# A change to a kernel

A Trainium2 kernel in raw Bass. Each change is traced through the code before it is run; then its result is given, and at the end why.

## The inputs

From the reference program:

~~~python
kernel_name = 'mk_prb_d2_jaxref_r4_862a79'
~~~

The reference program's inputs, by name, type and shape:

~~~text
L0_attn_x: float32 [2, 2048, 256]
L0_attn_Wqa: float32 [256, 64]
L0_attn_Wqb: float32 [64, 256]
L0_attn_Wkva: float32 [256, 32]
L0_attn_Wkvb: float32 [32, 128]
L0_attn_Wout: float32 [256, 256]
L0_attn_bout: float32 [256]
L0_ffn_Wg: float32 [256, 8]
L0_ffn_W_in: float32 [8, 256, 1024]
L0_ffn_W_out: float32 [8, 512, 256]
L1_attn_key_param: float32 [1, 32, 256]
L1_attn_Wq: float32 [256, 256]
L1_attn_bq: float32 [256]
L1_attn_Wk: float32 [256, 256]
L1_attn_bk: float32 [256]
L1_attn_Wv: float32 [256, 256]
L1_attn_bv: float32 [256]
L1_attn_Wo: float32 [256, 256]
L1_attn_bo: float32 [256]
L1_ffn_gate_w: float32 [8, 256]
L1_ffn_lb_bias: float32 [8]
L1_ffn_expert_gate_w: float32 [8, 128, 256]
L1_ffn_expert_up_w: float32 [8, 128, 256]
L1_ffn_expert_down_w: float32 [8, 256, 128]
L1_ffn_shared_gate_w: float32 [256, 256]
L1_ffn_shared_up_w: float32 [256, 256]
L1_ffn_shared_down_w: float32 [256, 256]
~~~

## The kernel

This version passes the check below. Parts that the changes do not touch are left out, as marked.

~~~python
from contextlib import ExitStack
import concourse.bass as bass
from concourse import mybir
F32 = mybir.dt.float32
F32R = mybir.dt.float32r
BF16 = mybir.dt.bfloat16
U32 = mybir.dt.uint32
ALU = mybir.AluOpType
ACT = mybir.ActivationFunctionType
AX = mybir.AxisListType
P = 128
B, S, E = 2, 2048, 256
NT = B * S
TILES = NT // P
EC = E // P
CH = 512
NCH = NT // CH
TPC = CH // P
H, KVH, D = 16, 4, 16
QL, KVL = 64, 32
NX, TOPK, F = 8, 2, 512
CAP = -(-TOPK * NT * 5 // (NX * 4))
SLOTS = NX * CAP
# ... lines 24 to 26 left out
LAT = QL + KVL
COMB = LAT + NX
NEG = -1.0e30
PARTS = 3
VW = 32
RUNS = ((0, 3), (3, 2), (5, 1))
STACK = 6 * D
HP = 2
HPAIRS = B * H // HP
TERMS = ((0, 0), (0, 1), (1, 0))
NQ = S // CH
QT = S // P
HEADS = B * H
def stack(d, q, k, n):
    head, cols = n % (H // HP) * HP, bass.ds(n // (H // HP) * S, S)
    for r, (g, m) in enumerate(RUNS):
        rows = slice(g * D, (g + m) * D)
        for h in range(HP):
            yield q[rows, h], d["q_parts"][0:m, bass.ds(head * D + h * D, D), cols].rearrange("a p n -> a p n")
        yield k[rows, :], d["k_parts"][r:r + 1, bass.ds(head // (H // KVH) * D, D), cols].to_broadcast([m, D, S])
def head_values(d, n):
    return d["v"][bass.ds(n // (H // HP) * NQ, NQ), bass.ds(n % (H // HP) // 2, 1)].rearrange("c o p n -> p (c o) n")
class Steps:
    def __init__(self, eng, sem):
        self.eng, self.sem, self.n = eng, sem, 0
# ... lines 52 to 56 left out
def latents(nc, d, s):
    with ExitStack() as ctx:
        def sb(name, shape, dt=F32):
            return ctx.enter_context(nc.sbuf_tensor(name, shape, dt))
        def pb(name, shape, dt=F32):
            return ctx.enter_context(nc.psum_tensor(name, shape, dt))
        def sem(name):
            return ctx.enter_context(nc.semaphore("lat_" + name))
# ... lines 65 to 73 left out
        cos = sb("cos", [P, S])
        sin = sb("sin", [P, S])
# ... lines 76 to 82 left out
        xn = [sb(f"xn{u}", [P, TPC, E]) for u in range(2)]
        xnT = [sb(f"xnT{u}", [P, EC, CH]) for u in range(2)]
        comb = [sb(f"comb{u}", [COMB, CH]) for u in range(2)]
        by_cos = [sb(f"by_cos{k}", [P, CH]) for k in range(3)]
        by_sin = [sb(f"by_sin{k}", [P, CH]) for k in range(3)]
        rot = [sb(f"rot{k}", [P, CH]) for k in range(3)]
        rest = [sb(f"rest{k}", [P, CH]) for k in range(3)]
        parts = [sb(f"parts{k}", [P, PARTS, CH], BF16) for k in range(3)]
        vtok = [sb(f"vtok{u}", [P, KVH, TPC, VW]) for u in range(2)]
        pT = pb("pT", [P, EC, CH])
        pC = pb("pC", [COMB, CH])
        pR = [pb(f"pR{m}", [P, 2, CH]) for m in range(2)]
# ... lines 95 to 125 left out
        ROUNDS = NCH // 2
        x_rows = d["x"].rearrange("b (c t p) e -> (b c) p t e", t=TPC, p=P)
        xn_rows = d["xn"].rearrange("(c t p) e -> c p t e", t=TPC, p=P)
        def one(ap, c):
            return ap[bass.ds(c, 1)].rearrange("o p t e -> (o p) t e")
        def rounds(eng, chunk):
            with eng.Fori(0, ROUNDS - 2) as j:
                for u in range(2):
                    chunk(2 * j + u, u, 4)
            for c in range(NCH - 4, NCH):
                chunk(c, c % 2, NCH - 1 - c)
        def rows_of(k):
            return P if k < 2 else KVH * D
        block = ctx.enter_context(nc.Block())
        @block.sync
        def _(sp):
# ... lines 142 to 151 left out
            def xn_store(c, u, load):
                sp.wait_ge(xn_ready, 4 * c + 4)
                if load:
                    sp.dma_start(x[u][:], one(x_rows, c + 2)).then_inc(x_in[u], 16)
                sp.dma_start(one(xn_rows, c), xn[u][:]).then_inc(xn_out[u], 16)
            def chunk(c, u, behind):
                if behind >= 2:
                    xn_store(c + 2, u, behind == 4)
                sp.wait_ge(vl_ready, 2 * c + 4)
                sp.dma_start(d["v"][bass.ds(c, 1)].rearrange("o h p n -> p (o h) n"),
                             vtok[u][:].rearrange("p h t n -> p h (t n)")).then_inc(v_out[u], 16)
                for k in range(PAIRS):
                    sp.wait_ge(low_ready, PAIRS * c + k + 1)
# ... lines 165 to 179 stand in the diff
            for u in range(2):
                sp.wait_ge(xn_out[u], 16 * (ROUNDS + 1))
                sp.wait_ge(v_out[u], 16 * (ROUNDS + 1))
            for k in range(PAIRS):
                sp.wait_ge(parts_out[k], 16 * (NCH + 1))
        @block.gpsimd
        def _(pool):
            def turned(c, k):
                pool.wait_ge(pair_used, 2 * (PAIRS * c + k) + 6)
                rows = rows_of(k)
                pool.tensor_tensor(rot[k][0:rows], by_cos[k][0:rows], by_sin[k][0:rows], ALU.add).then_inc(rot_ready, 1)
            def left(c, k):
                pool.wait_ge(high_ready, PAIRS * c + k + 1)
                rows = rows_of(k)
                pool.tensor_tensor(rest[k][0:rows], rot[k][0:rows], parts[k][0:rows, 0],
# ... lines 195 to 203 left out
        def _(act):
# ... lines 205 to 234 left out
            for dst, src in (
# ... lines 236 to 240 left out
            ):
                act.dma_start(dst, src).then_inc(weights_in, 16)
# ... lines 243 to 248 left out
            for dst, src in (
# ... lines 250 to 252 left out
            ):
                act.copy(dst, src).then_inc(swapped, 1)
# ... lines 255 to 259 left out
        def _(pe):
            def turn(c, u):
                pe.wait_ge(xn_ready, 4 * c + 4)
                pe.wait_ge(xnT_ready, 2 * c + 2)
                if not isinstance(c, int) or c:
                    pe.wait_ge(vl_ready, 2 * c)
                for t in range(TPC):
                    for k in range(EC):
                        ins = pe.transpose(pT[:, k, t * P:(t + 1) * P], xn[u][:, t, k * P:(k + 1) * P], ident[:])
# ... lines 269 to 275 left out
            def pair(c, u, k):
                n, m = PAIRS * c + k, (PAIRS * u + k) % 2
                pe.wait_ge(pair_used, 2 * n + 2)
                for a in range(2):
                    w = (wqb, wqb_swap)[a][:, k * P:(k + 1) * P] if k < 2 else (wk, wk_swap)[a][QL:LAT]
                    rows = slice(0, QL) if k < 2 else slice(QL, LAT)
                    ins = pe.matmul(pR[m][0:rows_of(k), a], w, comb[u][rows, :], start=True, stop=True)
# ... lines 283 to 312 left out
        def _(dve):
# ... lines 314 to 324 left out
            def normalise(c, u, x_loads):
# ... lines 326 to 329 left out
                for t in range(TPC):
                    dve.tensor_scalar(xn[u][:, t], x[u][:, t], mean_var[:, t, 0:1], rstd[:, t:t + 1],
                                      ALU.subtract, ALU.mult).then_inc(xn_ready, 1)
            def products(c, u, k):
                n, m = PAIRS * c + k, (PAIRS * u + k) % 2
                rows = rows_of(k)
                at = bass.ds(c % NQ * CH, CH)
                dve.wait_ge(pair_made, n + 1)
                dve.tensor_tensor(by_cos[k][0:rows], pR[m][0:rows, 0], cos[0:rows, at], ALU.mult).then_inc(pair_used, 1)
                dve.tensor_tensor(by_sin[k][0:rows], pR[m][0:rows, 1], sin[0:rows, at], ALU.mult).then_inc(pair_used, 1)
# ... lines 340 to 375 left out
def attention(nc, d, s):
    with ExitStack() as ctx:
        def sb(name, shape, dt=F32):
            return ctx.enter_context(nc.sbuf_tensor("at_" + name, shape, dt))
        def pb(name, shape, dt=F32):
            return ctx.enter_context(nc.psum_tensor("at_" + name, shape, dt))
# ... lines 382 to 396 stand in the diff
        junk = [sb(f"junk{i}", [P, CH], BF16) for i in range(4)]
        piece_max = sb("piece_max", [P, HP, QT, NQ])
        neg_max = sb("neg_max", [P, HP, QT])
        neg_rest = sb("neg_rest", [P, HP, QT])
        max_parts = sb("max_parts", [P, 2, HP, MR, HALF_T], BF16)
        max_rows = [sb(f"max_rows{i}", [HP * MR * HALF_T, P], BF16) for i in range(2)]
        wt = [sb(f"wt{i}", [P, CH]) for i in range(NE_)]
        raw = [sb(f"raw{i}", [P, CH]) for i in range(2)]
        xrow = [[sb(f"xrow{i}{k}", [P, E]) for k in range(2)] for i in range(2)]
        KT = TOPK * TILES
# ... lines 407 to 415 left out
        zeros = scratch(E)
        logits, gates = s["logits"], s["gates"]
        iota, below, ones = scratch(NX), scratch(P), scratch(KT)
# ... lines 419 to 427 left out
        loc, within, drop, slot, slot_low, slot_put, kept = (scratch(KT) for _ in range(7))
        FAR = float(1 << 20)
        pA = [pb(f"A{i}", [P, CH]) for i in range(NA)]
        pB = [pb(f"B{i}", [P, CH]) for i in range(NB)]
        pO = [pb(f"O{i}", [P, CH]) for i in range(2)]
        def pX_of(j):
            return pO[j % 2][:].rearrange("p (t n) -> p t n", t=TPC)
        def pM_of(b):
            return pA[b][0:HP * MR * HALF_T, 0:P // 2].bitcast(BF16)
# ... lines 437 to 443 stand in the diff
        exp_ready = sem("exp_ready")
        counted = sem("counted")
        counted_kept = sem("counted_kept")
        max_in = [sem(f"max_in{i}") for i in range(2)]
        a_made = sem("a_made")
        a_used = sem("a_used")
        max_step = sem("max_step")
        b_made = sem("b_made")
        wt_ready = sem("wt_ready")
        hidden = sem("hidden")
        wt_used = sem("wt_used")
# ... lines 455 to 457 left out
        xrow_in = [sem(f"xrow_in{i}") for i in range(2)]
        put = [sem(f"put{i}") for i in range(2)]
        A = [(i, 512 * m, min(512, P * (i + 1) - 512 * m)) for i in range(QT) for m in range(i // 4 + 1)]
        Bp = [(j, kt, max(0, kt - 4 * j) * P) for j in range(NQ) for kt in range(4 * j + 4)]
        NPC = len(A)
        assert len(Bp) == NPC
        HALF = sum(1 for a in A if a[0] < HALF_T)
        END = [sum(1 for b in Bp if b[0] <= j) for j in range(NQ)]
# ... lines 466 to 469 left out
        COUNT_AT = 12
        SHIFTS, CHOSEN, SLOTS_READY = 67, 71, 90
        BLANKS = SLOTS // P // 8
        PER_A = HP * NPC + 4
        PER_B = HP * NPC
# ... lines 475 to 481 stand in the diff
        def wait(eng, sm, v):
            if not isinstance(v, int) or v > 0:
                eng.wait_ge(sm, v)
        def pB_of(p, h, u):
            return pB[(HP * p + h + 2 * u) % NB]
        block = ctx.enter_context(nc.Block())
# ... lines 488 to 551 stand in the diff
                N = PER_B * n + HP * p + h
                block_ = wt[(HP * p + h) % NE_][:, q0:q0 + P]
                pool.wait_ge(wt_ready, N + 1)
                pool.affine_select(block_, block_, [[1, P]], ALU.is_ge, 0.0, base=0,
                                   channel_multiplier=-1).then_inc(hidden, 1)
            fetch(0)
            fetch(1)
            for n in range(HPAIRS):
                for p in range(NPC):
# ... lines 561 to 572 left out
                    elif n >= 4:
                        if p == END[1]:
                            dispatch(n)
                        if p == END[2] and n + 2 < HPAIRS:
# ... lines 577 to 580 left out
            for i in range(2):
                pool.wait_ge(put[i], 16 * 2 * TOPK * (HPAIRS // 2))
        @block.scalar
        def _(act):
            def raw_copy(n, j):
                G = NQ * n + j
                act.wait_ge(wt_used, PER_B * n + HP * END[j])
                wait(act, oT_made, G - 1)
                act.copy(raw[j % 2][:], pO[j % 2][:]).then_inc(o_ready, 1)
            def round_(n, u, first):
                for p in range(NPC):
                    j, kt, q0 = Bp[p]
                    for h in range(HP):
                        N = PER_B * n + HP * p + h
                        act.wait_ge(b_made, N + 1)
                        wait(act, wt_used, N - NE_ + 1)
                        act.activation(wt[(HP * p + h) % NE_][:, q0:CH], pB_of(p, h, u)[:, q0:CH], ACT.Exp,
                                       scale=D ** -0.5).then_inc(wt_ready, 1)
                    for jj in range(NQ):
                        late = jj == NQ - 1
                        if late and first:
# ... lines 602 to 608 stand in the diff
            round_(0, 0, True)
            act.wait_ge(route_step, SHIFTS)
            act.activation(shifted, shifted, ACT.Exp).then_inc(exp_ready, 1)
            act.activation(top_shift, top_shift, ACT.Exp).then_inc(exp_ready, 1)
            round_(1, 1, False)
            with act.Fori(1, HPAIRS // 2) as j:
                for u in range(2):
                    round_(2 * j + u, u, False)
# ... lines 617 to 631 stand in the diff
                wait(pe, a_used, N - NA + 1)
                pe.transpose(pM_of(b), max_parts[:, half].rearrange("p h a t -> p (h a t)"),
                             identb[:]).then_inc(a_made, 2)
# ... lines 635 to 649 stand in the diff
                if Bp[p4][1] == 0:
                    wait(pe, o_kept, NQ * n + j - 1)
                for p in range(p4, p4 + VG):
                    kt, q0 = Bp[p][1:]
                    for h in range(HP):
                        rows = slice(VW * (2 * h + kt % 2), VW * (2 * h + kt % 2 + 1))
                        late = kt == 1 and q0 > 0
# ... lines 657 to 663 stand in the diff
                G = NQ * n + j
                pe.wait_ge(o_ready, G + 1)
                for t in range(TPC):
                    ins = pe.transpose(pX_of(j)[:, t, :], raw[j % 2][:, t * P:(t + 1) * P], ident[:])
                ins.then_inc(oT_made, 1)
            def counts(n):
                slot = a_slot(COUNT_AT, HP - 1)
# ... lines 671 to 677 stand in the diff
                for p in range(NPC):
                    for h in range(HP):
# ... lines 680 to 686 stand in the diff
                            max_turn(n, 1, PER_A * (n + 1) + M1_SLOT, M1_SLOT % NA)
                        elif h == HP - 1 and p == M1_AT:
                            max_turn(n, 1, PER_A * (n + 1) + NA - 1, 0)
                        if h == HP - 1 and p == M0_AT and ahead:
                            max_turn(n + 1, 0, PER_A * (n + 1) + M0_SLOT, M0_SLOT % NA)
                        piece_b(n, u, p, h)
# ... lines 693 to 717 stand in the diff
            dve.memset(blank[:], 0.0).then_inc(filled, 1)
            dve.memset(piece_max[:], NEG).then_inc(filled, 1)
            dve.tensor_copy(identb[:], ident[:]).then_inc(filled, 1)
            dve.wait_ge(filled, 3)
            dve.wait_ge(consts_in, 16)
            def over_experts(ap):
                return ap.unsqueeze(len(ap.shape)).to_broadcast(list(ap.shape) + [NX])
            def choose(p):
# ... lines 726 to 747 left out
                elif p == 36:
                    dve.tensor_copy(belowb, below).then_inc(filled, 1)
            def place(p):
                if p == COUNT_AT:
                    slot_ = a_slot(COUNT_AT, HP - 1)
                    dve.wait_ge(counted, 2)
                    dve.tensor_copy(tile_before, pA[(slot_ + 1) % NA][:]).then_inc(counted_kept, 1)
                    dve.tensor_copy(tile_count, pA[(slot_ + 2) % NA][:]).then_inc(counted_kept, 1)
# ... lines 756 to 762 stand in the diff
                    dve.wait_ge(route_step, 79)
                    dve.tensor_tensor(run_count, run_count, tile_count, ALU.subtract).then_inc(route_step, 1)
                elif p == 22:
                    dve.wait_ge(route_step, 80)
                    dve.tensor_tensor(tile_before, run_count, tile_before, ALU.add).then_inc(route_step, 1)
# ... lines 768 to 773 left out
                elif p == 25:
# ... lines 775 to 777 left out
                    dve.scalar_tensor_tensor(slot, expert.rearrange("p k t -> p (k t)"), float(CAP), loc,
                                             ALU.mult, ALU.add).then_inc(route_step, 1)
                elif p == 27:
                    dve.wait_ge(route_step, 86)
                    dve.tensor_scalar(slot_low, slot, float(SLOTS - 1), None, ALU.min).then_inc(route_step, 1)
                    dve.tensor_tensor(slot_put, slot, drop, ALU.add).then_inc(route_step, 1)
# ... lines 784 to 814 left out
            def maximum(n, p, h):
                i, k0, w = A[p]
                slot = a_slot(p, h)
                diagonal = k0 + w == P * (i + 1)
                if diagonal:
                    wait(dve, a_used, PER_A * n + slot - 3)
                dve.wait_ge(a_made, PER_A * n + slot + 1)
                top = piece_max[:, h, i, k0 // CH:k0 // CH + 1]
                if diagonal:
                    ins = dve.tensor_tensor_reduce(junk[(HP * i + h) % 4][:, 0:w], pA[slot % NA][:, 0:w], hide[:, CH - w:CH], 1.0, NEG,
                                                   ALU.add, ALU.max, accum_out=top)
                else:
                    ins = dve.tensor_reduce(top, pA[slot % NA][:, 0:w], AX.X, ALU.max)
                ins.then_inc(a_used, 1)
            def max_copy(n, half, N, b):
                dve.wait_ge(a_made, N + 2)
                wait(dve, max_in[half], 32 * n)
                dve.tensor_copy(max_rows[half][:], pM_of(b)).then_inc(a_used, 2)
            def cut_max(n, half, step):
                t = slice(half * HALF_T, (half + 1) * HALF_T)
                base = CUTS * (2 * n + half)
                if step:
                    dve.wait_ge(max_step, base + step)
                if step == 0:
                    dve.wait_ge(a_used, PER_A * n + a_slot((HALF, NPC)[half] - 1, HP - 1) + 1)
                    ins = dve.tensor_reduce(neg_max[:, :, t], piece_max[:, :, t], AX.X, ALU.max, negate=True)
                elif step == 1:
                    ins = dve.tensor_copy(max_parts[:, half, :, 0], neg_max[:, :, t])
                elif step == 2:
                    ins = dve.tensor_tensor(neg_rest[:, :, t], neg_max[:, :, t], max_parts[:, half, :, 0], ALU.subtract)
                elif step == 3:
                    ins = dve.tensor_copy(max_parts[:, half, :, 1], neg_rest[:, :, t])
                else:
                    ins = dve.tensor_tensor(max_parts[:, half, :, 2], neg_rest[:, :, t], max_parts[:, half, :, 1],
                                            ALU.subtract)
                ins.then_inc(max_step, 1)
            def keep(n, j):
                dve.wait_ge(oT_made, NQ * n + j + 1)
                dst = attn[:, n // (H // HP) * QT + j * TPC:n // (H // HP) * QT + (j + 1) * TPC,
                           n % (H // HP) * HP:n % (H // HP) * HP + HP, :]
                src = pX_of(j).rearrange("p t (h a n) -> p t h n a", h=HP, n=VW)[:, :, :, 0:D + 1, :]
                dve.tensor_reduce(dst, src, AX.X, ALU.add).then_inc(o_kept, 1)
            CUT_1 = {k: k for k in range(CUTS)}
            CUT_0 = {HALF + k: k for k in range(CUTS)}
            def round_(n, ahead):
                for p in range(NPC):
                    if ahead:
                        for h in range(HP):
                            maximum(n + 1, p, h)
                    if n == 0:
                        choose(p)
                    elif n == 1:
                        place(p)
                    for jj in range(NQ):
                        late = jj == NQ - 1
                        if p == (END[jj] + LAG + VG) % NPC and not (late and n == 0):
                            keep(n - late, jj)
                    if p in CUT_1:
                        cut_max(n, 1, CUT_1[p])
                    if p == M1_AT and ahead:
                        max_copy(n, 1, PER_A * (n + 1) + M1_SLOT, M1_SLOT % NA)
                    elif p == M1_AT:
                        max_copy(n, 1, PER_A * (n + 1), 0)
                    if ahead and p in CUT_0:
                        cut_max(n + 1, 0, CUT_0[p])
                    if ahead and p == M0_AT:
                        max_copy(n + 1, 0, PER_A * (n + 1) + M0_SLOT, M0_SLOT % NA)
            for p in range(NPC):
                for h in range(HP):
                    maximum(0, p, h)
                if p == M1_AT:
                    dve.wait_ge(a_used, M1_SLOT)
# ... lines 887 to 894 left out
def layer1_weights(nc, d, s):
    with ExitStack() as ctx:
        def sb(name, shape, dt=F32):
            return ctx.enter_context(nc.sbuf_tensor("lw_" + name, shape, dt))
        def pb(name, shape, dt=F32):
            return ctx.enter_context(nc.psum_tensor("lw_" + name, shape, dt))
        def sem(name):
            return ctx.enter_context(nc.semaphore("lw_" + name))
# ... lines 903 to 919 left out
        zeros = sb("zeros", [P, P])
# ... lines 921 to 952 left out
        def _(sp):
# ... lines 954 to 959 left out
            ):
                sp.dma_start(dst, src, allow_slow_non_contiguous=True).then_inc(small_in, 16)
# ... lines 962 to 1038 left out
        def _(pool):
            for g in range(NQ):
                rows = slice(32 * g, 32 * g + NX)
# ... lines 1042 to 1074 left out
            st.did(dve.tensor_tensor(s["values"][:], values4[:].rearrange("p (g n) -> p g n", g=4),
                                     diag_v[:].rearrange("p a n -> p (a n)").unsqueeze(1).to_broadcast([P, 4, 4 * D]),
                                     ALU.mult))
# ... lines 1078 to 1090 left out
def experts(nc, d, s):
    with ExitStack() as ctx:
        def sb(name, shape, dt=F32):
            return ctx.enter_context(nc.sbuf_tensor("ex_" + name, shape, dt))
        def pb(name, shape, dt=F32):
            return ctx.enter_context(nc.psum_tensor("ex_" + name, shape, dt))
        def sem(name):
            return ctx.enter_context(nc.semaphore("ex_" + name))
# ... lines 1099 to 1138 left out
        def wait(eng, sm, v):
            if not isinstance(v, int) or v > 0:
                eng.wait_ge(sm, v)
# ... lines 1142 to 1162 left out
        def _(sp):
# ... lines 1164 to 1167 left out
            def rows(m, i):
                wait(sp, xT_made, m - 1)
                sp.dma_start(x[i][:], one(rows_in, m)).then_inc(x_loaded[i], 16)
            def round_(j, more):
                for i in range(PAIR):
                    m = PAIR * j + i
                    if i < PAIR - 2 or more:
                        rows(m + 2, i % 2)
                    if i % PER == 0 and (i < PER or more):
                        weights(2 * j + i // PER + 1)
# ... lines 1178 to 1184 left out
        def _(pe):
# ... lines 1186 to 1210 left out
            def round_(j, first, last):
                for i in range(PAIR):
                    m, w, b = PAIR * j + i, i // PER, i % 2
                    if i % PER == 0:
                        pe.wait_ge(w_low, CUTS * (2 * j + w) + CUTS_IN)
                    pe.wait_ge(xT_low, m + 1)
                    for f in range(FC):
                        hidden(m, b, w, f)
                        if f == 0 and not (last and i == PAIR - 1):
                            turn(m + 1, 1 - b)
                        if f == 1 and not (first and i == 0):
                            if i % PER == 1:
                                pe.wait_ge(w_low, CUTS * (2 * j + w + 1))
                            output(m - 1, 1 - b, (i - 1) % PAIR // PER)
# ... lines 1225 to 1239 left out
        def _(act):
# ... lines 1241 to 1261 left out
            def round_(j, first, last):
                for i in range(PAIR):
                    m, b = PAIR * j + i, i % 2
                    for f in range(FC):
                        gelus(m, f)
                        if f == 0 and not (last and i == PAIR - 1):
                            xT_copy(m + 1, 1 - b)
                        if f:
                            high(m, b, f - 1)
                        if f == 1 and not (first and i == 0):
                            keep(m - 1, 1 - b)
                        if f == 2 and not (first and i == 0):
                            store(m - 1, 1 - b)
                        if f == 2:
                            cuts(cut, j, i, last)
                    high(m, b, FC - 1)
# ... lines 1278 to 1289 left out
        def _(dve):
# ... lines 1291 to 1297 left out
            def round_(j, first, last):
                for i in range(PAIR):
                    m, b = PAIR * j + i, i % 2
                    for f in range(FC):
                        dve.wait_ge(act_ready, FC * m + f + 1)
                        if f == 0:
                            wait(dve, y_made, m - 1)
                        dve.tensor_tensor(h[b][:, f, :], act_a[f][:], pH[f][:, 1, :], ALU.mult).then_inc(h_ready, 1)
                        if f == 0 and not (last and i == PAIR - 1):
                            xT_rest(m + 1, 1 - b)
                        if f == 2:
                            cuts(cut, j, i, last)
# ... lines 1310 to 1316 left out
def mixing(nc, d, s):
    with ExitStack() as ctx:
        def sb(name, shape, dt=F32):
            return ctx.enter_context(nc.sbuf_tensor("mx_" + name, shape, dt))
        def pb(name, shape, dt=F32):
            return ctx.enter_context(nc.psum_tensor("mx_" + name, shape, dt))
        def sem(name):
            return ctx.enter_context(nc.semaphore("mx_" + name))
# ... lines 1325 to 1344 left out
        xn = [sb(f"xn{u}", [P, 2, E]) for u in range(2)]
        xnT = [sb(f"xnT{u}", [P, EC, 2 * P]) for u in range(2)]
        pA = [pb(f"A{u}", [P, EC, 2 * P]) for u in range(2)]
# ... lines 1348 to 1373 left out
        def wait(eng, sm, v):
            if not isinstance(v, int) or v > 0:
                eng.wait_ge(sm, v)
# ... lines 1377 to 1395 left out
        def _(pool):
            def tile(t, u):
# ... lines 1398 to 1402 left out
                for k in range(TOPK):
                    for w in range(2):
                        pool.indirect_dma_start(
                            out=ye[k][u][:, w, :], out_offset=None, in_=d["expert_out"],
                            in_offset=bass.IndirectOffsetOnAxis(ap=at_slot[u][:, k, w:w + 1], axis=0),
# ... lines 1408 to 1458 left out
        def _(act):
            def turned(t, u):
                act.wait_ge(aT_made, t + 1)
                wait(act, w_made, t - 1)
                act.copy(aT[u][:], pA[u][:]).then_inc(aT_ready, 1)
            def rest(t, u):
# ... lines 1465 to 1471 left out
                dst = d["x1nT"][:, :, bass.ds(t * 2 * P, 2 * P)].rearrange("k p n -> p k n")
                act.dma_start(dst, xnT[u][:]).then_inc(xnT_out[u], 16)
# ... lines 1474 to 1563 left out
def weighting(nc, d, s):
    with ExitStack() as ctx:
        def sb(name, shape, dt=F32):
            return ctx.enter_context(nc.sbuf_tensor("wg_" + name, shape, dt))
        def sem(name):
            return ctx.enter_context(nc.semaphore("wg_" + name))
# ... lines 1570 to 1572 left out
        ones = sb("ones", [P, P])
# ... lines 1574 to 1593 left out
        ones_ready = sem("ones_ready")
# ... lines 1595 to 1600 left out
        after = {}
# ... lines 1602 to 1615 left out
        def _(pool):
            pool.memset(ones[:], 1.0).then_inc(ones_ready, 1)
# ... lines 1618 to 1670 left out
        def _(act):
# ... lines 1672 to 1675 left out
            for t in range(TILES):
                c = t // TPC
                rows = slice(32 * (c % NQ), 32 * (c % NQ) + NX)
# ... lines 1679 to 1686 left out
        def _(pe):
# ... lines 1688 to 1692 left out
            pe.wait_ge(ones_ready, 1)
            pe.wait_ge(dve_step, after["sums"])
            pe.matmul(pS[:], ones[:], sums[:].rearrange("p a e -> p (a e)"), start=True, stop=True).then_inc(summed, 1)
def layer1(nc, d, s):
    with ExitStack() as ctx:
        def sb(name, shape, dt=F32):
            return ctx.enter_context(nc.sbuf_tensor("l1_" + name, shape, dt))
        def pb(name, shape, dt=F32):
            return ctx.enter_context(nc.psum_tensor("l1_" + name, shape, dt))
        def sem(name):
            return ctx.enter_context(nc.semaphore("l1_" + name))
# ... lines 1704 to 1725 left out
        pO = pb("O", [P, E])
# ... lines 1727 to 1769 left out
        def wait(eng, sm, v):
            if v > 0:
                eng.wait_ge(sm, v)
        block = ctx.enter_context(nc.Block())
        @block.sync
        def _(sp):
            sp.dma_start(z[1][:].rearrange("p t n -> p (t n)"), d["c_seg"]).then_inc(consts_in, 16)
            sp.dma_start(inv_k[:], d["c_inv_k"]).then_inc(consts_in, 16)
            def load(c):
                wait(sp, stored[c % 2], 16 * (c // 2))
                sp.dma_start(sumy[c % 2][:], xb_rows[c]).then_inc(base_in[c % 2], 16)
# ... lines 1781 to 1786 left out
            for u in range(2):
                sp.wait_ge(stored[u], 16 * (NCH // 2))
        @block.tensor
        def _(pe):
# ... lines 1791 to 1799 left out
            def turn(c, t):
                if t == 0:
                    pe.wait_ge(over_ready, c + 1)
                    pe.wait_ge(z_ready, TPC * min(NCH, c + 2))
# ... lines 1804 to 1815 left out
            def up(c, i):
# ... lines 1817 to 1827 left out
                if e < NX:
                    rows = slice(32 * (c % NQ), 32 * (c % NQ) + NX)
# ... lines 1830 to 1866 left out
        def _(act):
# ... lines 1868 to 1871 left out
            def mixed(c, t):
                n = TPC * c + t
                act.wait_ge(ao_made, n + 1)
                act.copy(s["mixed"][:, n, :], pO[:]).then_inc(ao_ready, 1)
            def columns(c, k):
                act.wait_ge(s["xT_in"][c // NQ], 16)
                wait(act, z_made, TPC * c)
                cols = xT[:, k, c // NQ * S:(c // NQ + 1) * S].rearrange("p (r j) -> p j r", j=QT)
                act.copy(xT_score[:, k], cols[:, c % NQ * TPC:(c % NQ + 1) * TPC, :]).then_inc(score_cols, 1)
            def high(c):
                act.wait_ge(s["xT_in"][c // NQ], 16)
                wait(act, up_made, MLPS * (c - 1))
                act.copy(xp[c % 2][:, 0], xT[:, :, c * CH:(c + 1) * CH]).then_inc(x_high, 1)
# ... lines 1885 to 1908 left out
        def _(dve):
# ... lines 1910 to 1914 left out
            def sort(c, step):
                k, lower = step // 2, step % 2
                size, dist = STAGES[k]
                src = z[c % 2][:].rearrange("p t n -> p (t n)") if k == 0 else order[(k - 1) % 2][:]
                sv = src.rearrange("p (b n) -> p b n", n=size)
                dv = order[k % 2][:].rearrange("p (b n) -> p b n", n=size)
                half = size // 2
# ... lines 1922 to 1929 left out
                if lower:
                    dve.tensor_tensor(dv[:, :, half:size], high, low_m, ALU.min).then_inc(sort_step, 1)
                else:
                    dve.tensor_tensor(dv[:, :, 0:half], low, high_m, ALU.max).then_inc(sort_step, 1)
# ... lines 1934 to 1961 left out
            def result(c):
                dve.wait_ge(base_in[c % 2], 16 * (c // 2 + 1))
                dve.wait_ge(down_made, MLPS * (c + 1))
                for q in range(PD):
                    rows = sumy[c % 2][:, 2 * q:2 * q + 2, :]
                    dve.tensor_tensor(rows, pD[q][:], rows, ALU.add).then_inc(y_ready, 1)
# ... lines 1968 to 1988 left out
def finish(nc, d, s):
    with ExitStack() as ctx:
        def sb(name, shape, dt=F32):
            return ctx.enter_context(nc.sbuf_tensor("fi_" + name, shape, dt))
        def pb(name, shape, dt=F32):
            return ctx.enter_context(nc.psum_tensor("fi_" + name, shape, dt))
        def sem(name):
            return ctx.enter_context(nc.semaphore("fi_" + name))
# ... lines 1997 to 2003 left out
        pO = [pb(f"O{u}", [P, 2, E]) for u in range(2)]
# ... lines 2005 to 2016 left out
        def wait(eng, sm, v):
            if not isinstance(v, int) or v > 0:
                eng.wait_ge(sm, v)
        def one(ap, t):
            return ap[bass.ds(t, 1)].rearrange("o p w e -> (o p) w e")
        block = ctx.enter_context(nc.Block())
        @block.sync
        def _(sp):
# ... lines 2025 to 2030 left out
            with sp.Fori(1, ROUNDS) as j:
# ... lines 2032 to 2039 left out
        def _(pe):
# ... lines 2041 to 2048 left out
            def project(t, u):
                pe.wait_ge(hT_ready, t + 1)
                wait(pe, res_ready, t - 1)
                for w in range(2):
                    for k in range(EC):
                        ins = pe.matmul(pO[u][:, w, :], hT[u][:, k, w * P:(w + 1) * P], wo[:, k, :],
# ... lines 2055 to 2060 left out
            with pe.Fori(2, ROUNDS) as j:
# ... lines 2062 to 2066 left out
        def _(act):
# ... lines 2068 to 2073 left out
            with act.Fori(1, ROUNDS) as j:
# ... lines 2075 to 2077 left out
        def _(dve):
            def gather(t, u):
                wait(dve, hT_made, t - 1)
                src = s["mixed"][:, bass.ds(2 * t // H * QT, QT), bass.ds(2 * t % H * D, 2 * D)]
                dve.tensor_copy(head[u][:].rearrange("p w (j n) -> p w j n", n=D),
                                src.rearrange("p j (w n) -> p w j n", w=2)).then_inc(head_ready, 1)
            def add(t, u):
# ... lines 2085 to 2087 left out
                dve.tensor_tensor(res[u][:], pO[u][:], part[u][:], ALU.add).then_inc(res_ready, 1)
# ... lines 2089 to 2093 left out
            with dve.Fori(1, ROUNDS - 1) as j:
# ... lines 2095 to 2099 left out
def build(nc, d):
    with ExitStack() as ctx:
        for name, shape, dt in (
            ("xn", [NT, E], F32), ("v", [NCH, KVH, P, TPC * VW], F32),
            ("q_parts", [PARTS, H * D, NT], BF16), ("k_parts", [PARTS, KVH * D, NT], BF16),
            ("buf", [SLOTS, E], F32), ("expert_out", [SLOTS, E], F32),
# ... lines 2106 to 2110 left out
        def keep(name, shape, dt=F32):
            s[name] = ctx.enter_context(nc.sbuf_tensor("s_" + name, shape, dt))
# ... lines 2113 to 2122 left out
        keep("to_scores", [P, EC, H * NPAT])
        keep("score_bias", [P, H * NPAT])
        keep("values", [P, 4, 4 * D])
        keep("neg_rows", [P, NX, P], BF16)
        keep("unsel", [P, NT // NQ], BF16)
        s["unsel_in"] = ctx.enter_context(nc.semaphore("unsel_in"))
# ... lines 2129 to 2140 stand in the diff
        experts(nc, d, s)
        mixing(nc, d, s)
        weighting(nc, d, s)
        keep("mixed", [P, TILES, E])
        layer1(nc, d, s)
        finish(nc, d, s)
# ... lines 2147 to 2155 left out
def constants():
# ... lines 2157 to 2160 left out
    angle = np.outer(np.arange(S, dtype=f), freq).astype(f)[:, at % D // 2].T
    sign = np.where(at % 2 == 0, f(-1), f(1))[:, None]
    hide = np.zeros((P, CH), f)
    hide[:, CH - P:] = np.where(at[None, :] > at[:, None], f(NEG), f(0))
    group = at // VW
# ... lines 2166 to 2178 left out
def kernel(**inputs):
# ... lines 2180 to 2187 left out
    d["out"] = nc.dram_tensor("out_0", (B, S, E), F32, kind="ExternalOutput").ap()
# ... lines 2189 to 2191 left out
~~~

## The check

Each version is built for the chip and then run in the instruction-level simulator with its race detector on. The run must end, and the outputs must be finite and agree with the reference within bounds. A version can fail by a data race, a semaphore race, a deadlock, NaN or inf, wrong values, a read of memory that it has not written, or a refusal by the build. The simulator fills memory that was never written with NaN and refuses most reads of bytes that still belong to an earlier tile. The race detector takes semaphore waits and drains, with what follows from them, as order. Queue order serves between TensorE's matmuls and transposes, except in the row-tile case below; on another engine it does not order a compute instruction's write after an earlier compute instruction's read, whatever the distance. It also counts as data races, when nothing orders them, two engines on one PSUM bank and 32-partition quadrant, reads included; two matmuls from different row tiles of one tiling mode into one bank and quadrant; and two Pool instructions in which different Q7 cores both read or both write the same 16 partitions, the cores being counted from each operand's start partition. A wait on an engine's compute instruction covers its earlier compute instructions. Most reads of SBUF or PSUM bytes last written under another tensor's name are refused, padding included.

## Change 1, to the kernel above

~~~diff
--- before.py
+++ after.py
@@ -165,15 +165,14 @@
                     dst = d["q_parts"][:, k * P:(k + 1) * P] if k < 2 else d["k_parts"]
                     sp.dma_start(dst[:, :, bass.ds(c * CH, CH)].rearrange("a p n -> p a n"),
                                  parts[k][0:rows_of(k)]).then_inc(parts_out[k], 16)
-                if isinstance(c, int) and c == NQ + 1:
-                    first_heads()
-            def first_heads():
+                if isinstance(c, int) and c < NCH - 1:
+                    first_heads(c - NQ)
+            def first_heads(r):
                 for k in range(PAIRS):
                     sp.wait_ge(parts_out[k], 16 * (NQ + 1))
-                for dst, src in stack(d, s["qa"], s["ka"], 0):
-                    sp.dma_start(dst, src).then_inc(s["a_in"][0], 16)
-                for dst, src in stack(d, s["qb"], s["kb"], 0):
-                    sp.dma_start(dst, src).then_inc(s["b_in"][0], 16)
+                for i, (dst, src) in enumerate(stack(d, s["q0"], s["k0"], 0)):
+                    if i // (HP + 1) == r:
+                        sp.dma_start(dst, src).then_inc(s["heads_in"][0], 16)
             for c in range(2):
                 xn_store(c, c, True)
             rounds(sp, chunk)
@@ -382,15 +381,13 @@
         def sem(name):
             return ctx.enter_context(nc.semaphore("at_" + name))
         attn, ident = s["attn"], s["ident"]
-        NA, NB, NE_ = 3, 3, 16
+        NA, NB, NE_ = 3, 3, 20
         MR = PARTS
         HALF_T = QT // 2
         QKS = STACK + MR
-        qa = [s["qa"], sb("qa1", [STACK, HP, S], BF16)]
-        ka = [s["ka"], sb("ka1", [STACK, S], BF16)]
-        qb = [s["qb"], sb("qb1", [QKS, HP, S], BF16)]
-        kb = [s["kb"], sb("kb1", [QKS, S], BF16)]
-        vs = [sb(f"v{u}", [P, NQ, TPC, VW]) for u in range(2)]
+        q = [s["q0"]] + [sb(f"q{i}", [QKS, HP, S], BF16) for i in range(1, 3)]
+        k = [s["k0"]] + [sb(f"k{i}", [QKS, S], BF16) for i in range(1, 3)]
+        vs = [sb(f"v{i}", [P, NQ, TPC, VW]) for i in range(3)]
         identb = sb("identb", [P, P], BF16)
         blank = sb("blank", [P, VW])
         hide = sb("hide", [P, CH])
@@ -437,7 +434,7 @@
         consts_in = sem("consts_in")
         filled = sem("filled")
         ones_ready = sem("ones_ready")
-        a_in, b_in = s["a_in"], s["b_in"]
+        heads_in = s["heads_in"]
         routing_in = sem("routing_in")
         buf_blank = sem("buf_blank")
         route_step = sem("route_step")
@@ -475,7 +472,7 @@
         assert PER_A % NA == 0 and PER_B % NE_ == 0
         DIAG = [HP * sum(1 for j, kt, q0 in Bp[:p] if kt >= 4 * j) for p in range(NPC + 1)]
         PER_D = DIAG[NPC]
-        LOADS = (HP + 1) * len(RUNS) * 16
+        LOADS = ((HP + 1) * len(RUNS) + 1) * 16
         def a_slot(p, h):
             return HP * p + h + 2 * (p > M1_AT) + 2 * (p > M0_AT)
         M1_SLOT, M0_SLOT = HP * M1_AT + 2, HP * M0_AT + 4
@@ -488,64 +485,55 @@
         @block.sync
         def _(sp):
             sp.dma_start(hide[:], d["c_hide"]).then_inc(consts_in, 16)
-            def load_a(n, u):
-                wait(sp, a_made, PER_A * (n - 1))
-                for dst, src in stack(d, qa[u], ka[u], n):
-                    sp.dma_start(dst, src).then_inc(a_in[u], 16)
-            def load_b(n, u):
-                wait(sp, wt_used, PER_B * (n - 1))
-                for dst, src in stack(d, qb[u], kb[u], n):
-                    sp.dma_start(dst, src).then_inc(b_in[u], 16)
-                sp.dma_start(vs[u][:].rearrange("p c t n -> p c (t n)"), head_values(d, n)).then_inc(b_in[u], 16)
-            def max_store(n, u, half, copied):
+            def load_values(n):
+                sp.dma_start(vs[n % 3][:].rearrange("p c t n -> p c (t n)"), head_values(d, n)).then_inc(heads_in[n % 3], 16)
+            def load(n):
+                wait(sp, wt_used, PER_B * (n - 2))
+                for dst, src in stack(d, q[n % 3], k[n % 3], n):
+                    sp.dma_start(dst, src).then_inc(heads_in[n % 3], 16)
+                load_values(n)
+            def max_store(n, half, copied):
                 sp.wait_ge(a_used, copied)
                 for h in range(HP):
-                    rows = qb[u][STACK:QKS, h, half * S // 2:(half + 1) * S // 2]
+                    rows = q[n % 3][STACK:QKS, h, half * S // 2:(half + 1) * S // 2]
                     sp.dma_start(rows.rearrange("a (t n) -> a t n", n=P),
                                  max_rows[half][h * MR * HALF_T:(h + 1) * MR * HALF_T, :]).then_inc(max_in[half], 16)
-            def round_(n, u):
-                max_store(n, u, 1, PER_A * (n + 1) + M1_SLOT + 2)
-                load_b(n + 1, 1 - u)
-                load_a(n + 2, u)
-                max_store(n + 1, 1 - u, 0, PER_A * (n + 1) + M0_SLOT + 2)
-            sp.dma_start(vs[0][:].rearrange("p c t n -> p c (t n)"), head_values(d, 0)).then_inc(b_in[0], 16)
-            load_a(1, 1)
+            load_values(0)
+            load(1)
             sp.dma_start(iota, d["c_iota"]).then_inc(routing_in, 16)
             sp.dma_start(below, d["c_below"]).then_inc(routing_in, 16)
-            max_store(0, 0, 0, M0_SLOT + 2)
-            for n in range(2):
-                round_(n, n)
-            with sp.Fori(1, HPAIRS // 2 - 1) as j:
-                for u in range(2):
-                    round_(2 * j + u, u)
-            max_store(HPAIRS - 2, 0, 1, PER_A * (HPAIRS - 1) + M1_SLOT + 2)
-            load_b(HPAIRS - 1, 1)
-            max_store(HPAIRS - 1, 1, 0, PER_A * (HPAIRS - 1) + M0_SLOT + 2)
-            max_store(HPAIRS - 1, 1, 1, PER_A * HPAIRS + 2)
+            max_store(0, 0, M0_SLOT + 2)
+            for n in range(HPAIRS):
+                last = n == HPAIRS - 1
+                max_store(n, 1, PER_A * HPAIRS + 2 if last else PER_A * (n + 1) + M1_SLOT + 2)
+                if n + 2 < HPAIRS:
+                    load(n + 2)
+                if not last:
+                    max_store(n + 1, 0, PER_A * (n + 1) + M0_SLOT + 2)
         @block.gpsimd
         def _(pool):
-            for u in range(2):
-                pool.memset(kb[u][STACK:QKS], 1.0).then_inc(ones_ready, 1)
+            pool.memset(zeros, 0.0).then_inc(ones_ready, 1)
+            pool.wait_ge(ones_ready, 1)
+            pool.memset(ones, 1.0).then_inc(ones_ready, 1)
             pool.wait_ge(ones_ready, 2)
-            pool.memset(zeros, 0.0).then_inc(ones_ready, 1)
-            pool.wait_ge(ones_ready, 3)
-            pool.memset(ones, 1.0).then_inc(ones_ready, 1)
-            pool.wait_ge(ones_ready, 4)
             pool.memset(onesb, 1.0).then_inc(ones_ready, 1)
-            pool.wait_ge(ones_ready, 5)
+            for i in range(3):
+                pool.wait_ge(ones_ready, 3 + i)
+                pool.memset(k[i][STACK:QKS], 1.0).then_inc(ones_ready, 1)
+            pool.wait_ge(ones_ready, 6)
             def fetch(n):
-                for k in range(2):
-                    t = 2 * n + k
+                for w in range(2):
+                    t = 2 * n + w
                     if n >= 2:
                         pool.wait_ge(put[n % 2], 16 * 2 * TOPK * (n // 2))
-                    pool.dma_start(xrow[n % 2][k][:], d["xn"][t * P:(t + 1) * P]).then_inc(xrow_in[n % 2], 16)
+                    pool.dma_start(xrow[n % 2][w][:], d["xn"][t * P:(t + 1) * P]).then_inc(xrow_in[n % 2], 16)
             def dispatch(n):
                 pool.wait_ge(xrow_in[n % 2], 32 * (n // 2 + 1))
-                for k in range(2):
-                    for c in (2 * n + k, TILES + 2 * n + k):
+                for w in range(2):
+                    for c in (2 * n + w, TILES + 2 * n + w):
                         pool.indirect_dma_start(
                             out=d["buf"], out_offset=bass.IndirectOffsetOnAxis(ap=s["slot_put"][:, c:c + 1], axis=0),
-                            in_=xrow[n % 2][k][:], in_offset=None, bounds_check=SLOTS - 1, oob_is_err=False,
+                            in_=xrow[n % 2][w][:], in_offset=None, bounds_check=SLOTS - 1, oob_is_err=False,
                         ).then_inc(put[n % 2], 16)
             def causal(n, p, h):
                 j, kt, q0 = Bp[p]
@@ -602,7 +590,7 @@
                             continue
                         if p == (END[jj] + LAG) % NPC:
                             raw_copy(n - late, jj)
-            act.wait_ge(ones_ready, 3)
+            act.wait_ge(ones_ready, 1)
             blanks = d["buf"].rearrange("(a p r) e -> a p r e", p=P, r=8)
             for a in range(BLANKS):
                 act.dma_start(blanks[a], zeros.unsqueeze(1).to_broadcast([P, 8, E])).then_inc(buf_blank, 16)
@@ -617,15 +605,13 @@
             raw_copy(HPAIRS - 1, NQ - 1)
         @block.tensor
         def _(pe):
-            pe.wait_ge(filled, 3)
-            pe.wait_ge(ones_ready, 2)
-            def piece_a(n, u, p, h):
+            def piece_a(n, p, h):
                 i, k0, w = A[p]
                 slot = a_slot(p, h)
                 if p == 0 and h == 0:
-                    pe.wait_ge(a_in[u], LOADS * (n // 2 + 1))
+                    pe.wait_ge(heads_in[n % 3], LOADS * (n // 3 + 1) - 16 * (n == 0))
                 wait(pe, a_used, PER_A * n + slot - NA + 1)
-                pe.matmul(pA[slot % NA][:, 0:w], qa[u][:, h, i * P:(i + 1) * P], ka[u][:, k0:k0 + w],
+                pe.matmul(pA[slot % NA][:, 0:w], q[n % 3][0:STACK, h, i * P:(i + 1) * P], k[n % 3][0:STACK, k0:k0 + w],
                           start=True, stop=True).then_inc(a_made, 1)
             def max_turn(n, half, N, b):
                 pe.wait_ge(max_step, CUTS * (2 * n + half) + CUTS)
@@ -635,15 +621,14 @@
             def piece_b(n, u, p, h):
                 j, kt, q0 = Bp[p]
                 if p == 0 and h == 0:
-                    pe.wait_ge(b_in[u], (LOADS + 16) * (n // 2 + 1))
                     pe.wait_ge(max_in[0], 32 * (n + 1))
                 if p == END[1] and h == 0:
                     pe.wait_ge(max_in[1], 32 * (n + 1))
                 again = 2 * (u == 0 and p == 0 and h == 0)
                 wait(pe, wt_ready, PER_B * n + HP * p + h - NB + 1 + again)
-                pe.matmul(pB_of(p, h, u)[:, q0:CH], kb[u][:, kt * P:(kt + 1) * P],
-                          qb[u][:, h, j * CH + q0:(j + 1) * CH], start=True, stop=True).then_inc(b_made, 1)
-            def values(n, u, p4):
+                pe.matmul(pB_of(p, h, u)[:, q0:CH], k[n % 3][:, kt * P:(kt + 1) * P],
+                          q[n % 3][:, h, j * CH + q0:(j + 1) * CH], start=True, stop=True).then_inc(b_made, 1)
+            def values(n, p4):
                 pe.wait_ge(wt_ready, PER_B * n + HP * (p4 + VG))
                 wait(pe, hidden, PER_D * n + DIAG[p4 + VG])
                 j = Bp[p4][0]
@@ -657,7 +642,7 @@
                         if late:
                             pe.matmul(pO[j % 2][rows, 0:q0], blank[:], wt[(HP * p4 + h) % NE_][:, 0:q0],
                                       start=True, stop=False)
-                        pe.matmul(pO[j % 2][rows, q0:CH], vs[u][:, kt // TPC, kt % TPC, :],
+                        pe.matmul(pO[j % 2][rows, q0:CH], vs[n % 3][:, kt // TPC, kt % TPC, :],
                                   wt[(HP * p + h) % NE_][:, q0:CH], start=kt < 2 and not late,
                                   stop=kt >= 4 * j + 2).then_inc(wt_used, 1)
             def turn(n, j):
@@ -671,7 +656,7 @@
                 pe.wait_ge(a_used, PER_A * (n + 1) + slot + 1)
                 pe.wait_ge(route_step, CHOSEN)
                 pe.wait_ge(filled, 4)
-                pe.wait_ge(ones_ready, 5)
+                pe.wait_ge(ones_ready, 3)
                 pe.matmul(pA[(slot + 1) % NA][:], belowb, chosen, start=True, stop=True).then_inc(counted, 1)
                 pe.matmul(pA[(slot + 2) % NA][:], onesb, chosen, start=True, stop=True).then_inc(counted, 1)
             def round_(n, u, first, ahead):
@@ -680,7 +665,7 @@
                         if n == 1 and p == COUNT_AT + 1 and h == 0:
                             pe.wait_ge(counted_kept, 2)
                         if ahead:
-                            piece_a(n + 1, 1 - u, p, h)
+                            piece_a(n + 1, p, h)
                         if n == 1 and p == COUNT_AT and h == HP - 1:
                             counts(n)
                         if h == HP - 1 and p == M1_AT and ahead:
@@ -693,25 +678,28 @@
                     p4 = p - LAG - VG + 1
                     if p4 % VG == 0:
                         if p4 >= 0:
-                            values(n, u, p4)
+                            values(n, p4)
                         elif not first:
-                            values(n - 1, 1 - u, NPC + p4)
+                            values(n - 1, NPC + p4)
                     for j in range(NQ):
                         late = j == NQ - 1
                         if p == (END[j] + LAG + VG - 1) % NPC and not (late and first):
                             turn(n - late, j)
             for p in range(NPC):
                 for h in range(HP):
-                    piece_a(0, 0, p, h)
+                    piece_a(0, p, h)
                 if p == M1_AT:
                     pe.wait_ge(a_made, M1_SLOT)
                     pe.sem_inc(a_made, 2)
                 if p == M0_AT:
+                    pe.wait_ge(filled, 3)
+                    pe.wait_ge(ones_ready, 6)
+                    pe.wait_ge(heads_in[0], LOADS)
                     max_turn(0, 0, M0_SLOT, M0_SLOT % NA)
             for n in range(HPAIRS):
                 round_(n, n % 2, n == 0, n + 1 < HPAIRS)
             for p4 in range(NPC - LAG // VG * VG - VG, NPC, VG):
-                values(HPAIRS - 1, 1, p4)
+                values(HPAIRS - 1, p4)
             turn(HPAIRS - 1, NQ - 1)
         @block.vector
         def _(dve):
@@ -756,7 +744,7 @@
                 elif COUNT_AT < p <= COUNT_AT + NX:
                     e = p - COUNT_AT - 1
                     dve.wait_ge(counted_kept, 2)
-                    dve.wait_ge(ones_ready, 5)
+                    dve.wait_ge(ones_ready, 3)
                     dve.tensor_tensor_scan(by_expert(run_count)[:, :, e], ones, by_expert(tile_count)[:, :, e],
                                            0.0, ALU.mult, ALU.add).then_inc(route_step, 1)
                 elif p == 21:
@@ -2129,12 +2117,10 @@
         s["xT_in"] = [ctx.enter_context(nc.semaphore(f"xT_in{b}")) for b in range(B)]
         with ExitStack() as heads:
             for name, shape, dt in (
-                ("qa", [STACK, HP, S], BF16), ("ka", [STACK, S], BF16),
-                ("qb", [STACK + PARTS, HP, S], BF16), ("kb", [STACK + PARTS, S], BF16),
+                ("q0", [STACK + PARTS, HP, S], BF16), ("k0", [STACK + PARTS, S], BF16),
             ):
                 s[name] = heads.enter_context(nc.sbuf_tensor("s_" + name, shape, dt))
-            for name in ("a_in", "b_in"):
-                s[name] = [heads.enter_context(nc.semaphore(f"{name}{u}")) for u in range(2)]
+            s["heads_in"] = [heads.enter_context(nc.semaphore(f"heads_in{i}")) for i in range(3)]
             latents(nc, d, s)
             attention(nc, d, s)
         layer1_weights(nc, d, s)
~~~

### Trace

1. Hunks in order.
- latents/sync: `first_heads(r)` now runs at int chunks with `c < NCH - 1`; it writes `q0`, `k0` and increments `heads_in[0]`.
- Attention buffers: `NE_` 16 to 20; `qa/ka/qb/kb` pairs become three `q`, three `k` (99 rows); three `vs`.
- Semaphore alias: `heads_in` replaces `a_in`, `b_in`.
- `LOADS` becomes ((2+1)*3+1)*16 = 160.
- Sync: one `load(n)` on slot n % 3, fully unrolled, and `load_values(0)` first.
- Pool: new order of memsets; loop name `w`.
- Act: zeros wait 3 to 1.
- PE: waits moved from the head of the stream to M0_AT; operands on n % 3; `piece_a` takes rows 0:96; counts wait 3.
- DVE: scan wait 3.
- build: `q0`, `k0`, and three `heads_in`.

2. Sizes. `A` has 4*(1+2+3+4) = 40 pieces, and so has `Bp`; NPC = 40, END = [4, 12, 24, 40], PER_A = 84, PER_B = 80. The assert holds: 84 % 3 = 0 and 80 % 20 = 0. Space per partition: the old operands were 4*8192/2*2 + 4*4096 = 49152 bytes, the new ones 3*8192 + 3*4096 = 36864. `vs` adds 2048 and `wt` adds 4*2048 = 8192. The net is 2048 bytes less, and build keeps 12288 less during latents. Space closes.

3. Latents trips. NCH = 8, so the int chunks are 4..7; `first_heads` runs for c = 4, 5, 6 with r = 0, 1, 2. `stack` yields 9 pairs, and `i // 3 == r` selects 0-2, 3-5, 6-8. All nine are issued once, 144 increments on `heads_in[0]`. Are chunks 0..3 in DRAM by then? The wait is `parts_out[k]` at 16*5 = 80, and the closing wait 16*(NCH+1) shows an offset of 16, so 80 means four stores. Could chunk 4's store, already issued, fill part of that 80? `parts[k]` has a single buffer per k, so its rewrite for chunk 4 would have to follow store 3. The lines that gate that rewrite are left out; nothing printed shows a gap. The stores at c = 4..7 touch columns 2048 on, the reads columns 0:2048.

4. `piece_a(0)`. PE waits `pe.wait_ge(heads_in[n % 3], LOADS * (n // 3 + 1) - 16 * (n == 0))`, which is 160 - 16 = 144 for n = 0. Which increments can make 144? The nine stack DMAs bring 144. The sync stream of attention issues `load_values(0)` with no wait before it in that stream, and it does `.then_inc(heads_in[n % 3], 16)` on the same `heads_in[0]`. The total outstanding is therefore 160, and 144 can be reached by eight stack DMAs plus the values DMA, or by partial engine counts of several.

5. Is something ordering the stack DMAs before `load_values(0)`? The end of latents/sync waits `xn_out`, `v_out` and `parts_out`, never `heads_in[0]`; the semaphore is new in this change, so no unchanged line waits on it. The Trainium skill's page DMA: Bandwidth & Descriptors states that completion is not FIFO per issuing engine, and that two in-flight DMAs sharing a semaphore can satisfy a wait before the first has landed. The end of a block stops engine streams; the kernel itself waits explicitly for its other DMAs there, which suggests that a DMA can outlive it. Before the change `a_in[0]` carried only the nine stack DMAs and was waited at exactly 144, while the values went to `b_in[0]`, waited at 160. Merging them made the first wait a partial one.

6. The consequence: PE's wait can be counted as met with `load_values(0)` in place of one stack load's increment. The later `pe.wait_ge(heads_in[0], LOADS)` at M0_AT is a full count, but it stands after pieces of `piece_a(0)` from p = 0 on. It does not cover them.

7. Other trips of the slot ring. n = 1: `heads_in[1]` at 160, exactly `load(1)`. n = 3: 320 on `heads_in[0]`, 160 plus ten DMAs of `load(3)`; full. n = 15: 15//3+1 = 6, 960, and loads 0, 3, 6, 9, 12, 15 give 960. `load(3)` waits `wt_used` 80, which follows every values(0) matmul and so every `piece_b(0)`; `load(15)` waits 1040, beyond round 12. Overwrites are ordered.

8. `max_store(n + 1, 0)` writes rows 96:99 of q[(n+1) % 3]; the previous user is round n-2. In iteration n `load(n + 2)` waited 80n, so that round is done. At n = 14 no load is issued, but `load(15)` already waited 80*13, covering round 12. Ordered. Hang? `load(n+2)` needs values(n-1), whose tail PE issues early in round n, and `max_store(n,1)` precedes it. No cycle.

9. `piece_b` lost its `b_in` wait; `piece_a` of the same n waited the full count one round before, and for n = 0 the M0_AT wait does. Ones rows of `k`: memset increments 4, 5, 6, and PE waits 6 before any `piece_b`. `identb` and `blank` are covered by `filled` 3 before the first `max_turn`. `zeros` is increment 1, `ones` 2, `onesb` 3, the last two each behind a pool wait, so waits 1 and 3 are exact. Matmul operands match: 96 rows each in `piece_a`, 99 in `piece_b`, all from partition 0.

10. `wt` with 20 slots: Act waits `wt_used` at N - 19. The late blank matmul rereads slot p4 after it was counted, but Act also needs `b_made` of N + 20, ten pieces on, a larger distance than the eight of before. LAG and VG are left out; the distance only grew.

11. Weighing. One fault stands out: the wait at 144 on `heads_in[0]`, which the unordered values DMA can help meet. It is the first PE wait in attention and is structural, present on any timing, so a detector of semaphore races should name it. The underlying read of `q0`/`k0` against a stack DMA could be named as a data race instead, less likely. The forecast is a semaphore race; the remaining doubt is whether the block's end or queue treatment orders the latents loads.

Verdict before the run: it fails with a semaphore race (chance of passing: 17 in 100).

### Result

The version failed with a semaphore race.

~~~text
SemaphoreRace: SP (I-1217) increments semaphore 103:heads_in0 from 144 to 160 and is not ordered after PE (I-4229)'s wait for it >= 144, which can be met by SP (I-196) (incremented it to 16), SP (I-197) (incremented it to 32), SP (I-198) (incremented it to 48), SP (I-212) (incremented it to 64), SP (I-213) (incremented it to 80), SP (I-214) (incremented it to 96), SP (I-226) (incremented it to 112), SP (I-227) (incremented it to 128), SP (I-228) (incremented it to 144) and also by SP (I-197) (incremented it to 32), SP (I-198) (incremented it to 48), SP (I-212) (incremented it to 64), SP (I-213) (incremented it to 80), SP (I-214) (incremented it to 96), SP (I-226) (incremented it to 112), SP (I-227) (incremented it to 128), SP (I-228) (incremented it to 144) and this update: on hardware the wait may pass after either.
~~~

## Trying a fix

Steps 4 to 6 of the trace found this: the wait >= 144 is PE's first wait in `piece_a(0)`, I-196 to I-228 are the nine stack loads, and I-1217 is the values load. The repair makes that wait count all 160.

~~~diff
--- before.py
+++ after.py
@@ -610,5 +610,5 @@
                 slot = a_slot(p, h)
                 if p == 0 and h == 0:
-                    pe.wait_ge(heads_in[n % 3], LOADS * (n // 3 + 1) - 16 * (n == 0))
+                    pe.wait_ge(heads_in[n % 3], LOADS * (n // 3 + 1))
                 wait(pe, a_used, PER_A * n + slot - NA + 1)
                 pe.matmul(pA[slot % NA][:, 0:w], q[n % 3][0:STACK, h, i * P:(i + 1) * P], k[n % 3][0:STACK, k0:k0 + w],
~~~

At 160 the wait needs all ten DMAs on `heads_in[0]`, so no uncounted increment can help meet it; `load(3)` is issued only after `wt_used` reaches 80, behind this wait. `load_values(0)` waits on nothing, so no deadlock is added, and no space changes. The later wait at `M0_AT` becomes redundant. The remaining risk is a hidden fault in the three-slot ring or the 20 `wt` slots, where left-out lines count. Chance of passing: 87 in 100.

The patched version passed the check.

The run confirms that a first wait at 160 removes the semaphore race; the patched version was not run on a chip. The patch cures the fault, since the wait now needs all ten DMAs. It gives up one overlap: the first `piece_a` now also waits for `vs[0]`, which it does not read. `pe.wait_ge(heads_in[0], LOADS)` at `M0_AT` is now redundant and could go.

## Why change 1 failed

The rule is the one the trace took from the DMA page: with DMAs in flight on one semaphore, a wait below their full total can be met before a given one has landed. An increment outside the count is safe when it is ordered after the wait or after the increments that the wait counted, and the values DMA was neither. Before the change, `a_in[0]` carried the stack DMAs alone.

The trace in hindsight. Steps 4 and 5 decided it: 144 can be met without one stack DMA's increment, and nothing printed orders that increment before the values DMA's.

Step 8 holds, its last case included: `max_store(15, 0)` writes `q[0]`, last used in round 12, and `load(15)`, issued in iteration 13, waits PER_B * 13 = 1040, which covers rounds 0 to 12.

Step 3 rested on left-out lines for the gating of `parts[k]`, and step 10 on unseen LAG and VG. The patched version carries both unchanged and passes. The result settles step 11's doubt: in the check, the block's end does not order the latents loads' increments before the values DMA's increment.

To carry over. When a change merges two DMA semaphores into one, check that every increment which a wait does not count is ordered after that wait or after the increments that the wait counts; otherwise a wait short by one DMA's 16 can be met by the wrong DMA.
